# A change to a kernel

A Trainium2 kernel in Tile. Each change is traced through the code before it is run; then its result is given, and at the end why.

## The inputs

From the reference program:

~~~python
kernel_name = 'mk_decoder_preln_d2_seqx_r4_3b2358'
~~~

The reference program's inputs, by name, type and shape:

~~~text
x: float32 [16, 112, 512]
ctx_2048: float32 [16, 375, 512]
mask_BxSx4224_bf0: bool [16, 112, 1056]
L0_attn_weight_qkv: float32 [768, 512]
L0_attn_weight_proj: float32 [512, 512]
L0_xattn_ln_w: float32 [512]
L0_xattn_ln_b: float32 [512]
L0_xattn_wq: float32 [2048, 512]
L0_xattn_wq_scale: float32 []
L0_xattn_q_in_scale: float32 [512]
L0_xattn_wqx: float32 [2048, 512]
L0_xattn_wqx_scale: float32 []
L0_xattn_qx_in_scale: float32 [512]
L0_xattn_wk: float32 [1024, 512]
L0_xattn_wk_scale: float32 []
L0_xattn_k_in_scale: float32 [512]
L0_xattn_wv: float32 [1024, 512]
L0_xattn_wv_scale: float32 []
L0_xattn_v_in_scale: float32 [512]
L0_xattn_w_kv_x: float32 [2048, 512]
L0_xattn_qln_w: float32 [128]
L0_xattn_qln_b: float32 [128]
L0_xattn_kln_w: float32 [128]
L0_xattn_kln_b: float32 [128]
L0_xattn_qxln_w: float32 [128]
L0_xattn_qxln_b: float32 [128]
L0_xattn_kxln_w: float32 [128]
L0_xattn_kxln_b: float32 [128]
L0_xattn_wproj: float32 [512, 4096]
L0_xattn_proj_w_scale: float32 []
L0_xattn_proj_in_scale: float32 []
L0_xattn_proj_smooth: float32 [4096]
L0_ffn_gate_w: float32 [512, 8]
L0_ffn_w1: float32 [8, 512, 448]
L0_ffn_w2: float32 [8, 448, 512]
L0_ffn_w3: float32 [8, 512, 448]
L0_ffn_sw1: float32 [512, 448]
L0_ffn_sw2: float32 [448, 512]
L0_ffn_sw3: float32 [512, 448]
L0_ffn_expert_bias: float32 [8]
L1_attn_Wq: float32 [512, 512]
L1_attn_bq: float32 [512]
L1_attn_Wk: float32 [512, 512]
L1_attn_bk: float32 [512]
L1_attn_Wv: float32 [512, 512]
L1_attn_bv: float32 [512]
L1_attn_Wo: float32 [512, 512]
L1_attn_bo: float32 [512]
L1_xattn_wq: float32 [512, 512]
L1_xattn_wk: float32 [512, 512]
L1_xattn_wv: float32 [512, 512]
L1_xattn_wo: float32 [512, 512]
L1_ffn_W_up: float32 [2048, 512]
L1_ffn_W_gate: float32 [2048, 512]
L1_ffn_W_down: float32 [512, 2048]
~~~

## The kernel

This version passes the check below. Parts that the changes do not touch are left out, as marked.

~~~python
import math
from contextlib import ExitStack, contextmanager
import concourse.bass as bass
import concourse.tile as tile
from concourse import mybir
from concourse._compat import with_exitstack
from concourse.masks import make_identity
F32 = mybir.dt.float32
F32R = mybir.dt.float32r
BF16 = mybir.dt.bfloat16
U16 = mybir.dt.uint16
I32 = mybir.dt.int32
# ... lines 13 to 17 left out
P = 128
B, S, D = 16, 112, 512
SC = 375
CC = 125
NCH = 3
KC = D // P
# ... lines 24 to 26 left out
E, HID = 8, 448
HC = 112
MOE_WIDTHS = (KC * HID, KC * HID, 4 * D)
MT = (2 * B * S + E * (P - 1)) // P
# ... lines 31 to 33 left out
EPS = 1e-5
# ... lines 35 to 42 left out
class Ctx:
    @contextmanager
    def stage(self, name, **banks):
        pool = lambda n, **kw: self.tc.tile_pool(name=n, bufs=1, reuse_waits="tile", **kw)
        with pool(f"ps_{name}", space=PSUM) as self.psum, pool(name) as wk:
            self.banks = banks
            yield wk
def chunks(slot, at, c, n, rows=P):
    return slot[:rows, at : at + c * n].rearrange("p (c n) -> p c n", c=c)
def new_piece(k, what, dt=F32):
    return k.wpool.tile([P, PIECE], dt, tag="w", name=f"w_{what}", bufs=PIECES)
def load_piece(k, what, src):
    piece = new_piece(k, what)
    k.nc.sync.dma_start(out=piece[:, : src.shape[-1]], in_=src)
    return piece
def load_pieces(k, what, src, widths):
    pieces, at = [], 0
# ... lines 60 to 63 left out
def row_stats(k, rows, t):
    nc, n = k.nc, len(rows)
    st = k.small.tile([t, n, 6], F32, tag="bn_st", name="bn_st")
    mv = k.small.tile([t, n, 2], F32, tag="bn_mv", name="bn_mv")
    rs = k.small.tile([t, n], F32, tag="bn_rs", name="bn_rs")
# ... lines 69 to 73 left out
def normalize(k, dst, src, mv, rs, i):
    k.nc.vector.tensor_scalar(
        dst, src, mv[:, i, 0:1], rs[:, i : i + 1], ALU.subtract, ALU.mult
    )
def transposed(k, src, t):
    ps = k.psum.tile([P, KC, t], F32, tag="tr", name="ps_xt", bufs=k.banks["tr"])
    for c in range(KC):
        k.nc.tensor.transpose(ps[:, c, :], src[:, c * P : (c + 1) * P], k.ident[:t, :t])
    return ps
def block_xt(k, wk, rows, t):
    nc = k.nc
    xt = wk.tile([P, KC, len(rows) * t], F32, tag="xt", name="xt", bufs=1)
    mv, rs = row_stats(k, rows, t)
    for i, r in enumerate(rows):
        xn = wk.tile([t, D], F32, tag="xn", name="xn", bufs=2)
# ... lines 89 to 91 left out
class NarrowQuad:
    def __init__(self, k, wk, t, q, keys, v, dst, scale):
        self.k, self.wk, self.t, self.q, self.keys, self.v = k, wk, t, q, keys, v
        self.dst, self.scale = dst, scale
    def scores(self):
        k, nc, t, wk = self.k, self.k.nc, self.t, self.wk
        ps = k.psum.tile([t, 4, 512], F32, tag="quad", name="ps_s", bufs=1)
        for j in range(4):
            nc.tensor.matmul(
                ps[:, j, : 4 * t], k.ident_bf[:t, :t], bc(k.mask.unsqueeze(1), [t, 4, t]),
                start=True, stop=False,
            )
        for r in range(4):
            for j in range(4):
                rows = slice(32 * j, 32 * j + 32)
                nc.tensor.matmul(
                    ps[:, j, r * t : (r + 1) * t], self.q(r)[rows], self.keys(r)[rows],
                    start=False, stop=r == 3,
                )
        mx = k.small.tile([t, 4, 4], F32, tag="nq_m", name="nq_m")
        nc.vector.tensor_reduce(
            mx, ps[:, :, : 4 * t].rearrange("p j (r c) -> p j r c", r=4), AX.X, ALU.max
        )
        nc.vector.tensor_scalar(mx, mx, -self.scale, None, ALU.mult)
        self.pr = []
        for r in range(4):
            sums = k.small.tile([t, 4], F32, tag="nq_s", name="nq_s")
            pr = wk.tile([t, 4, t], F32, tag="pr", name="pr", bufs=6)
            for j in range(4):
                nc.scalar.activation(
                    pr[:, j, :], ps[:, j, r * t : (r + 1) * t], AF.Exp, bias=mx[:, j, r : r + 1],
                    scale=self.scale, accum_out=sums[:, j : j + 1],
                )
            nc.vector.reciprocal(sums, sums)
            nc.gpsimd.tensor_tensor(pr, pr, bc(sums.unsqueeze(2), [t, 4, t]), ALU.mult)
            self.pr.append(pr)
    def transpose_probs(self, r):
        k, nc, t = self.k, self.k.nc, self.t
        ps = k.psum.tile([t, 4, t], F32, tag="tr", name="ps_pt", bufs=1)
        for j in range(4):
            nc.tensor.transpose(ps[:, j, :], self.pr[r][:, j, :], k.ident[:t, :t])
        self.pt = self.wk.tile([t, 4, t], F32, tag="ptt", name="ptt", bufs=2)
        nc.scalar.copy(self.pt, ps)
    def values(self, r):
        k, nc, t = self.k, self.k.nc, self.t
        if r == 0:
            self.av = k.psum.tile([P, 4, t], F32, tag="acc", name="ps_av", bufs=1)
        for j in range(4):
            nc.tensor.matmul(
                self.av[32 * j : 32 * j + 32, r, :], self.v(r, j), self.pt[:, j, :],
                start=True, stop=True,
            )
        if r == 3:
            nc.vector.tensor_copy(self.dst, self.av)
def narrow_attention(k, blocks):
    for step in blocks[0].before():
        step()
    todo, after = [], []
    for i, block in enumerate(blocks):
        todo += blocks[i + 1].before() if i + 1 < len(blocks) else []
        for group in range(block.groups):
            share = -(-len(todo) // (block.groups - group))
            quad = block.quad(group)
            quad.scores()
            for r in range(4):
                for _ in range(share // 4 + (r < share % 4)):
                    if todo:
                        todo.pop(0)()
                if r == 0 and after:
                    after.pop(0)()
                quad.transpose_probs(r)
                quad.values(r)
            after.append(lambda block=block, group=group: block.after(group))
    after.pop(0)()
# ... lines 166 to 176 left out
def out_rows(k, at, w, i, t, nk=KC):
    po = k.psum.tile([t, D], F32, tag="mm", name="ps_o", bufs=k.banks["mm"])
# ... lines 179 to 183 left out
class Attn0Block:
    def __init__(self, k, wk, first, groups):
        self.k, self.wk, self.first, self.groups = k, wk, first, groups
        self.rows = chunks(new_piece(k, "rows"), 0, GB, D)
        for i in range(groups):
            n = first + i
            k.nc.scalar.dma_start(
                out=self.rows[:, i, :], in_=k.a["x_sb"][n * P : (n + 1) * P, :]
            )
        self.rows = [self.rows[:, i, :] for i in range(groups)]
        self.at = {}
    def before(self):
        k, wk, nc, n = self.k, self.wk, self.k.nc, self.groups * P
        w0, w1, _ = k.weights["attn0"]
# ... lines 198 to 204 left out
        def wide(dst, w):
            ps = k.psum.tile([P, 512], F32, tag="mm", name="ps_q", bufs=2)
            for c in range(KC):
                nc.tensor.matmul(ps[:, :n], w[:, c], self.xt[:, c, :n], start=c == 0, stop=c == 3)
            nc.vector.tensor_copy(dst, ps[:, :n])
        def queries(g):
            wide(self.qt[:, g, :n], wq[:, :, g * P : (g + 1) * P])
        def values(i):
            pv = k.psum.tile([P, P], F32, tag="mm", name="ps_v", bufs=2)
            for c in range(KC):
                nc.tensor.matmul(
                    pv, self.xt[:, c, i * P : (i + 1) * P], wv[:, c, :], start=c == 0, stop=c == 3
                )
            nc.scalar.copy(self.vn[:, i, :], pv)
        return (
            [start, lambda: wide(self.kt[:, :n], wkk)]
            + [lambda g=g: queries(g) for g in range(4)]
            + [lambda i=i: values(i) for i in range(self.groups)]
            + ([lambda: first_weights(k, wk)] if self.first == GB else [])
        )
    def quad(self, i):
        self.at[i] = self.wk.tile([P, KC, P], F32, tag="at", name="at", bufs=2)
        tok = slice(i * P, (i + 1) * P)
# ... lines 228 to 231 left out
    def after(self, i):
        k, n = self.k, self.first + i
        po = out_rows(k, self.at[i], chunks(k.weights["attn0"][2], 0, KC, 512), 0, P)
        k.nc.vector.tensor_tensor(self.rows[i], self.rows[i], po, ALU.add)
        k.nc.sync.dma_start(out=k.x_dram[n * P : (n + 1) * P, :], in_=self.rows[i])
        last = n == B * S // P - 1
        for m in ([n - 1] if n else []) + ([n] if last else []):
            k.nc.sync.dma_start(
                out=k.x[m * P // B : (m + 1) * P // B],
# ... lines 241 to 247 stand in the diff
        mask = causal_mask(k, wk, P)
        m3 = mask.rearrange("p (a b) -> p a b", b=16)
        nc.gpsimd.affine_select(
            out=m3, in_=m3, pattern=[[16, 8], [0, 16]], compare_op=ALU.is_ge, fill=NEG,
            base=15, channel_multiplier=-1,
        )
        mask_to_bf(k, wk, mask)
        narrow_attention(
            k, [Attn0Block(k, wk, i, min(GB, total - i)) for i in range(0, total, GB)]
        )
def scaled_shift(k, dst, src, at):
    k.nc.scalar.activation(
        dst, src, AF.Identity, bias=k.vec[:, at + 1 : at + 2], scale=k.vec[:, at : at + 1]
    )
def rsqrt(k, dst, src, scale, bias):
    nc, n = k.nc, src.free_size()
    nc.gpsimd.tensor_scalar(dst, src, scale, bias, ALU.mult, ALU.add)
# ... lines 265 to 275 stand in the diff
    nc.vector.tensor_tensor(t, y, m, ALU.add)
    nc.gpsimd.tensor_tensor(dst, t, m, ALU.subtract)
class Weights:
    PARTS = {
        "self": (
            (0, 0, 512, 0, True), (1, 0, 256, 4, True), (1, 1024, 256, 8, False),
            (2, 0, 512, None, False),
        ),
        "cross": ((0, 0, 512, 12, True), (1, 0, 512, None, False)),
    }
# ... lines 286 to 302 stand in the diff
        n = heads.shape[1]
        mean = k.small.tile([P, 16], F32, tag="w_mean", name="w_mean")[:, :n]
# ... lines 305 to 327 stand in the diff
def two_parts(k, out, lhs, w, first=True, last=True):
    n = w[0].shape[1]
    for c in range(n):
        for i in range(2):
            k.nc.tensor.matmul(
# ... lines 333 to 377 stand in the diff
        for i in (1, 2):
            two_parts(k, pkv[:, 2 * i - 2 : 2 * i, :], lambda c: xq[:, i, c, :], self.w.get(i))
        self.v = wk.tile([S, 2, P], F32, tag="v", name="v", bufs=4)
        sq = wk.tile([S, 6, P], F32, tag="sq", name="sq", bufs=1)
        var = k.small.tile([S, 6], F32, tag="su_v", name="su_v")
        self.qk = wk.tile([S, 6, P], F32, tag="qk", name="qk", bufs=2)
        nc.scalar.activation(sq[:, :4], pq, AF.Square)
        nc.vector.tensor_reduce(var[:, :4], sq[:, :4], AX.X, ALU.add)
        nc.scalar.activation(sq[:, 4:], pkv[:, :2, :], AF.Square)
        nc.vector.tensor_reduce(var[:, 4:], sq[:, 4:], AX.X, ALU.add)
        rsqrt(k, var, var, 1.0 / P, EPS)
        for at, n, ps in ((0, 4, pq), (4, 2, pkv[:, :2, :])):
            nc.vector.tensor_tensor(
                self.qk[:, at : at + n], ps, bc(var[:, at : at + n].unsqueeze(2), [S, n, P]),
                ALU.mult,
            )
        nc.scalar.copy(self.v, pkv[:, 2:, :])
    def transpose(self):
        k, wk, nc = self.k, self.wk, self.k.nc
# ... lines 397 to 417 stand in the diff
            nc.scalar.activation(
                self.pr[:, h, :], ps[:, h, :], AF.Exp, bias=mx[:, h : h + 1], scale=scale,
                accum_out=sums[:, h : h + 1],
            )
        nc.vector.reciprocal(sums, sums)
# ... lines 423 to 436 stand in the diff
                start=True, stop=True,
            )
        self.o = smooth_fp8(k, wk, av, 4 * self.q)
# ... lines 440 to 446 stand in the diff
    o = wk.tile([P, 4, S], F32R, tag="r8_o", name="r8_o", bufs=2)
# ... lines 448 to 454 stand in the diff
    order, then = [], 0
    for b in range(B):
        order.append((0, b))
        while then < (b - 2) * 11 // 13:
            order.append((1, then))
            then += 1
    order += [(1, b) for b in range(then, B)]
# ... lines 462 to 500 stand in the diff
    mx = k.small.tile([t, 1], F32, tag="ex_m", name="ex_m", bufs=4)
    nc.vector.tensor_reduce(mx, src, AX.X, ALU.max)
    nc.vector.tensor_scalar(mx, mx, -scale, None, ALU.mult)
    nc.scalar.activation(dst, src, AF.Exp, bias=mx, scale=scale, accum_out=sums)
class CrossUnit:
    def __init__(self, k, wk, q, b, w):
        self.k, self.wk, self.q, self.b, self.w = k, wk, q, b, w
        self.xq = wk.tile([P, KC, S], F32R, tag="xq", name="xq", bufs=2)
        k.nc.sync.dma_start(out=self.xq.bitcast(F32), in_=k.xx_dram[b])
        self.ct = wk.tile([P, KC, SC], F32, tag="ct", name="ct", bufs=2)
        k.nc.sync.dma_start(out=self.ct, in_=k.a["ctx_t"][b])
    def normed(self, dst, src):
        k, nc = self.k, self.k.nc
        t, n = src.shape[:2]
        sq = self.wk.tile([P, 4, P], F32, tag="sq", name="sq", bufs=2)[:t, :n]
        var = k.small.tile([P, n], F32, tag=f"cu_v{n}", name="cu_v")[:t]
        nc.scalar.activation(sq, src, AF.Square)
        nc.vector.tensor_reduce(var, sq, AX.X, ALU.add)
        rsqrt(k, var, var, 1.0 / P, EPS)
        nc.vector.tensor_tensor(dst, src, bc(var.unsqueeze(2), [t, n, P]), ALU.mult)
    def queries(self):
        k, wk = self.k, self.wk
        pq = k.psum.tile([S, 4, P], F32, tag="mm", name="ps_q", bufs=3)
        two_parts(k, pq, lambda c: self.xq[:, c, :], self.w.get(0))
        self.qn = wk.tile([S, 4, P], F32, tag="qn", name="qn", bufs=1)
        self.normed(self.qn, pq)
    def keys_values(self, ch):
        k, wk, nc = self.k, self.wk, self.k.nc
        w = chunks(self.w.kv, 0, KC, 512)
        if ch == 0:
            self.kn = wk.tile([CC, NCH, 2, P], F32, tag="kn", name="kn", bufs=1)
            self.vn = wk.tile([CC, NCH, 2, P], F32, tag="vn", name="vn", bufs=2)
        pkv = k.psum.tile([CC, 4, P], F32, tag="mm", name="ps_kv", bufs=3)
        for c in range(KC):
            nc.tensor.matmul(
                pkv, self.ct[:, c, ch * CC : (ch + 1) * CC], w[:, c, :], start=c == 0, stop=c == 3
            )
        self.normed(self.kn[:, ch], pkv[:, 0:2, :])
        nc.scalar.copy(self.vn[:, ch], pkv[:, 2:4, :])
    def transpose(self):
        k, wk, nc = self.k, self.wk, self.k.nc
        self.qt = wk.tile([P, 4, S], F32, tag="qt", name="qt", bufs=2)
        ps = k.psum.tile([P, 4, S], F32, tag="tr", name="ps_t", bufs=2)
        for h in range(4):
            nc.tensor.transpose(ps[:, h, :], self.qn[:, h, :], k.ident[:S, :S])
        scaled_shift(k, self.qt, ps, V_QXLN)
        self.kt = wk.tile([P, 2, SC], F32, tag="kt", name="kt", bufs=2)
        for g in range(2):
            ps = k.psum.tile([P, NCH, CC], F32, tag="tr", name="ps_t", bufs=2)
            for ch in range(NCH):
                nc.tensor.transpose(ps[:, ch, :], self.kn[:, ch, g, :], k.ident[:CC, :CC])
            scaled_shift(k, self.kt[:, g, :], ps.rearrange("p a b -> p (a b)"), V_KXLN)
    def scores(self, heads):
        k, wk, nc = self.k, self.wk, self.k.nc
        if heads[0] == 0:
            self.pr = wk.tile([S, 4, SC], F32, tag="pr", name="pr", bufs=2)
        sums = k.small.tile([S, 2], F32, tag="cx_s", name="cx_s")
        for i, h in enumerate(heads):
            ps = k.psum.tile([S, SC], F32, tag="sc", name="ps_s", bufs=2)
            nc.tensor.matmul(ps, self.qt[:, h, :], self.kt[:, h // 2, :], start=True, stop=True)
            exp_rows(k, self.pr[:, h, :], ps, 1.0 / math.sqrt(P), sums[:, i : i + 1])
        nc.vector.reciprocal(sums, sums)
        for i, h in enumerate(heads):
            pr = self.pr[:, h, :]
            nc.vector.tensor_scalar(pr, pr, sums[:, i : i + 1], None, ALU.mult)
    def transpose_probs(self):
        k, wk, nc = self.k, self.wk, self.k.nc
        self.pt = wk.tile([CC, NCH, 4, S], F32, tag="pt", name="pt", bufs=2)
        for ch in range(NCH):
            ps = k.psum.tile([CC, 4, S], F32, tag="tr", name="ps_pt", bufs=2)
            for h in range(4):
                nc.tensor.transpose(
                    ps[:, h, :], self.pr[:, h, ch * CC : (ch + 1) * CC], k.ident[:S, :S]
                )
            nc.scalar.copy(self.pt[:, ch], ps)
    def values(self):
        k, wk, nc = self.k, self.wk, self.k.nc
        av = k.psum.tile([P, 4, S], F32, tag="sc", name="ps_av", bufs=2)
        for g in range(2):
            for ch in range(NCH):
                nc.tensor.matmul(
                    av[:, 2 * g : 2 * g + 2, :], self.vn[:, ch, g, :],
                    self.pt[:, ch, 2 * g : 2 * g + 2, :], start=ch == 0, stop=ch == NCH - 1,
                )
        self.o = smooth_fp8(k, wk, av, 16 + 4 * self.q)
    def output(self):
        add_output(self.k, self.b, self.o, self.w.get(1))
def stage_fp8_cross(k):
    with k.stage("s2b", mm=3, tr=2, sc=2, acc=1) as wk:
        units = []
        for n in range(4 * B + 2):
            q, b = divmod(n, B)
            new = last = None
            if q < 4:
                if b == 0:
                    w = k.next_w
                new = CrossUnit(k, wk, q, b, w)
                units.append(new)
                new.queries()
                new.keys_values(0)
            if 0 < n <= 4 * B:
                last = units[n - 1]
                last.scores((0, 1))
            if new:
                new.keys_values(1)
            if last:
                last.scores((2, 3))
            if new:
                new.keys_values(2)
            if last:
                last.transpose_probs()
            if n > 1:
                units[n - 2].output()
            if last:
                last.values()
# ... lines 616 to 622 stand in the diff
    nc = k.nc
    gw = wk.tile([P, KC, E], F32, tag="gw", name="gw")
    nc.sync.dma_start(out=gw, in_=k.a["L0_ffn_gate_w"].rearrange("(c p) e -> p c e", p=P))
    bias = wk.tile([S, E], F32, tag="gbias", name="gbias")
    nc.sync.dma_start(out=bias, in_=k.a["gate_bias"].partition_broadcast(S))
    sh = [S, B, E]
    new = lambda n: wk.tile(sh, F32, tag=n, name=n)
    one = lambda n: wk.tile([S, B], F32, tag=n, name=n)
    io, s, bs, c = (new(f"g_{n}") for n in ("io", "s", "bs", "c"))
# ... lines 632 to 636 left out
    ps = k.psum.tile(sh, F32, tag="acc", name="ps_g", bufs=1)
# ... lines 638 to 645 left out
    nc.vector.tensor_tensor(s, ps, wide(m), ALU.subtract)
# ... lines 647 to 649 left out
    nc.vector.tensor_tensor(s, s, wide(d), ALU.mult)
    nc.vector.tensor_tensor(bs, s, bc(bias.unsqueeze(1), sh), ALU.add)
    hot, gate = [], []
    for i in range(2):
        nc.vector.tensor_reduce(m, bs, AX.X, ALU.max)
        nc.vector.tensor_tensor(c, bs, wide(m), ALU.is_equal)
        nc.vector.scalar_tensor_tensor(c, c, -64.0, io, ALU.mult, ALU.add)
        nc.vector.tensor_reduce(d, c, AX.X, ALU.min)
        eq, g = new(f"g_eq{i}"), one(f"g_g{i}")
        nc.vector.tensor_tensor(eq, c, wide(d), ALU.is_equal)
        if i == 0:
            nc.vector.scalar_tensor_tensor(bs, eq, NEG, bs, ALU.mult, ALU.add)
        nc.vector.tensor_tensor(c, s, eq, ALU.mult)
        nc.vector.tensor_reduce(g, c, AX.X, ALU.add)
        hot.append(eq)
        gate.append(g)
    return hot, gate
def prefix(k, wk, x, n, tag):
    step, i = 1, 0
    while step < n:
        y = wk.tile(list(x.shape), F32, tag=f"{tag}{i % 2}", name=tag)
        k.nc.vector.tensor_copy(y[:, :step], x[:, :step])
        k.nc.vector.tensor_tensor(y[:, step:], x[:, step:], x[:, : n - step], ALU.add)
        x, step, i = y, 2 * step, i + 1
    return x
def routes(k, wk, hot, gate):
    nc = k.nc
    sh = [S, B, E]
    new = lambda n, shape, dt=F32: wk.tile(shape, dt, tag=n, name=n)
    sel = new("g_c", sh)
    nc.vector.tensor_tensor(sel, hot[0], hot[1], ALU.add)
    lower, ones = new("lower", [S, S]), new("ones", [S, S])
# ... lines 682 to 686 left out
    within = k.psum.tile(sh, F32, tag="acc", name="ps_w", bufs=1)
    nc.tensor.matmul(within, lower, sel, start=True, stop=True)
    rank = new("g_s", sh)
    nc.vector.tensor_copy(rank, within)
    per_b = k.psum.tile(sh, F32, tag="acc", name="ps_b", bufs=1)
    nc.tensor.matmul(per_b, ones, sel, start=True, stop=True)
    tot = new("g_tot", sh)
# ... lines 694 to 696 left out
    steps = new("g_st", [S, B])
# ... lines 698 to 700 left out
    over = new("g_over", [S, E, B])
# ... lines 702 to 705 left out
    nt = new("g_nt", [S, E])
    nc.vector.tensor_reduce(nt, over, AX.X, ALU.add)
    end = prefix(k, wk, nt, E, "g_end")
    first = new("g_first", [S, E])
    nc.vector.tensor_tensor(first, end, nt, ALU.subtract)
    tiles = new("g_ti", [S, MT])
    nc.gpsimd.iota(
        tiles, pattern=[[1, MT]], base=0, channel_multiplier=0, allow_small_or_imprecise_dtypes=True
    )
    past = new("g_past", [1, MT, E])
# ... lines 716 to 718 left out
    exp_f, exp_i = new("g_ef", [1, MT]), new("g_ei", [1, MT], I32)
# ... lines 720 to 729 left out
    tab = k.psum.tile([P, 2, MT], F32, tag="acc", name="ps_tab", bufs=1)
    slots = []
    for i in range(2):
# ... lines 733 to 742 left out
        slot = new(f"g_slot{i}", [S, B], I32)
        nc.vector.scalar_tensor_tensor(slot, t, float(P), pos, ALU.mult, ALU.add)
        slots.append(slot)
        what = new(f"g_what", [S, B, 2, MT])
        at = what[:, :, 0, :]
# ... lines 748 to 778 left out
def shared_expert(k, wk, xt, g):
# ... lines 780 to 783 left out
    for f in range(4):
        cols = slice(f * HC, (f + 1) * HC)
        p1 = k.psum.tile([HC, NT], F32, tag="sc", name="ps_1", bufs=2)
        p3 = k.psum.tile([HC, NT], F32, tag="mm", name="ps_3", bufs=3)
# ... lines 788 to 797 left out
        po = k.psum.tile([S, D], F32, tag="mm", name="ps_o", bufs=3)
# ... lines 799 to 810 left out
    p1 = k.psum.tile([P, HID], F32, tag="sc", name="ps_1", bufs=2)
    p3 = k.psum.tile([P, HID], F32, tag="mm", name="ps_3", bufs=3)
# ... lines 813 to 818 left out
    nc.scalar.activation(sl, p1, AF.Silu, scale=gate)
# ... lines 820 to 824 left out
    ps = k.psum.tile([HC, 4, P], F32, tag="tr", name="ps_ht", bufs=2)
# ... lines 826 to 829 left out
    po = k.psum.tile([P, D], F32, tag="mm", name="ps_y", bufs=3)
# ... lines 831 to 835 left out
def stage_moe(k):
    nc = k.nc
    with k.stage("s3", mm=3, tr=2, sc=2, acc=1) as wk:
        xt = wk.tile([P, KC, B * S], F32, tag="xts", name="xts")
        for g in range(NB):
            rows = [k.x[:, g * GB + i, :] for i in range(GB)]
            mv, rs = row_stats(k, rows, S)
            for i in range(GB):
                b = g * GB + i
                xn = wk.tile([P, D], F32, tag="row", name="xn", bufs=5)[:S]
# ... lines 846 to 849 left out
        idx, weight, slots, expert = routes(k, wk, hot, gate)
        for g in range(NB // 2):
            shared_expert(k, wk, xt, g)
        for j in range(MT):
            e = nc.sync.value_load(expert[:, j : j + 1], min_val=0, max_val=E - 1)
            src = k.a["moe_w"][bass.ds(e, 1)].rearrange("o p n -> (o p) n")
# ... lines 856 to 863 left out
        for what in ("attn1", "cross1"):
# ... lines 865 to 870 left out
class Attn1Block:
    def __init__(self, k, wk, g, rows):
        self.k, self.wk, self.g, self.groups, self.bias = k, wk, g, GB, rows
        self.at = {}
    def before(self):
        k, wk, nc = self.k, self.wk, self.k.nc
# ... lines 877 to 886 left out
            ps = k.psum.tile([P, NT], F32, tag="mm", name="ps_q", bufs=2)
# ... lines 888 to 895 left out
        def values(i):
            self.vn[i] = wk.tile([S, D], F32, tag="vn", name="vn", bufs=7)
            pv = out_rows(k, self.xt, wv, i, S)
            nc.vector.tensor_tensor(self.vn[i], pv, self.bias[:, 0, :], ALU.add)
# ... lines 900 to 906 left out
        self.at[i] = self.wk.tile([P, KC, S], F32, tag="at", name="at", bufs=2)
# ... lines 908 to 924 left out
def stage_cross1(k):
    nc = k.nc
    wq, wkk, wv, wo = (chunks(w, 0, KC, D) for w in k.weights["cross1"])
    scale = 1.0 / math.sqrt(D)
    with k.stage("s5", mm=3, tr=2, sc=2, acc=1) as wk:
        k.ternary.scales(wk)
        todo = [(q, m) for q in (0, 1) for m in range(3)]
        for g in range(NB):
# ... lines 933 to 937 left out
                    pp = k.psum.tile([P, NT], F32, tag="mm", name="ps_p", bufs=3)
# ... lines 939 to 944 left out
            for i in range(GB):
# ... lines 946 to 957 left out
                ps = k.psum.tile([S, SC + S], F32, tag="sc", name="ps_s", bufs=2)
# ... lines 959 to 966 left out
                pr = wk.tile([S, SC + S], F32, tag="pr", name="pr", bufs=2)
# ... lines 968 to 971 left out
                pt = k.psum.tile([CC, 4, S], F32, tag="tr", name="ps_pt", bufs=2)
# ... lines 973 to 980 left out
                av = k.psum.tile([P, KC, S], F32, tag="acc", name="ps_av", bufs=1)
                for f in range(KC):
                    cols = slice(f * P, (f + 1) * P)
# ... lines 984 to 990 left out
                at = wk.tile([P, KC, S], F32, tag="at", name="at", bufs=2)
# ... lines 992 to 994 left out
class Ternary:
    def __init__(self, k, pool):
        self.k, self.w = k, {}
        self.sums = pool.tile([P, 3, FQ], F32, tag="t_sums", name="t_sums")
        self.s = pool.tile([P, 3], F32, tag="t_s", name="t_s")
        self.half = pool.tile([P, 2, 3], F32, tag="t_half", name="t_half")
    def part(self, q, m):
        return self.k.a["ffn_w"][q][:, PIECE * m : PIECE * (m + 1)]
# ... lines 1003 to 1012 left out
        pt = self.k.psum.tile([P, 3], F32, tag="acc", name="ps_tot", bufs=1)
# ... lines 1014 to 1029 left out
def stage_ffn(k):
    nc, t = k.nc, k.ternary
    with k.stage("s6", mm=3, tr=2, sc=2, acc=1) as wk:
        todo = [(q, m) for q in (2, 3) for m in range(3)]
        for g in range(NB):
            rows = [k.x[:, g * GB + i, :] for i in range(GB)]
            xt = wk.tile([P, 2, KC, NT], F32R, tag="xt", name="xt", bufs=2)
            mv, rs = row_stats(k, rows, S)
            for i, r in enumerate(rows):
                xn = wk.tile([S, D], F32, tag="xn", name="xn", bufs=2)
                normalize(k, xn, r, mv, rs, i)
                ps = k.psum.tile([P, KC, S], F32, tag="sc", name="ps_xt", bufs=2)
                for c in range(KC):
                    nc.tensor.transpose(ps[:, c, :], xn[:, c * P : (c + 1) * P], k.ident[:S, :S])
                tok = slice(i * S, (i + 1) * S)
                halves(k, xt[:, 0, :, tok], xt[:, 1, :, tok], ps)
            out = [
                k.psum.tile([S, D], F32, tag="mm" if i < 3 else "acc", name="ps_o", bufs=3 if i < 3 else 1)
                for i in range(GB)
            ]
            def down(n, h):
                q, f = divmod(n, 4)
                wd = chunks(t.w[q, 2], 0, 4, D)
                for i in range(GB):
                    for part in range(2):
                        nc.tensor.matmul(
                            out[i], h[:, part, i * S : (i + 1) * S], wd[:, f, :],
                            start=n == 0 and part == 0, stop=n == 4 * FQ - 1 and part == 1,
                        )
            for n in range(4 * FQ):
                q, f = divmod(n, 4)
                if todo and f == 0:
                    for m in range(3):
                        w = wk.tile([P, 2048], F32, tag="tern", name="tern", bufs=2)
                        t.load(wk, *todo.pop(0), w)
                cols = slice(f * P, (f + 1) * P)
                pu = k.psum.tile([P, NT], F32, tag="sc", name="ps_u", bufs=2)
                pg = k.psum.tile([P, NT], F32, tag="tr", name="ps_g", bufs=2)
                for m, pp in enumerate((pu, pg)):
                    w = chunks(t.w[q, m], 0, KC, 512)
                    for c in range(KC):
                        for part in range(2):
                            nc.tensor.matmul(
                                pp, w[:, c, cols], xt[:, part, c, :],
                                start=c == 0 and part == 0, stop=c == 3 and part == 1,
                            )
                sl = wk.tile([P, NT], F32, tag="sl", name="sl", bufs=2)
                nc.scalar.activation(sl, pu, AF.Silu, scale=t.s[:, 0:1])
                hf = wk.tile([P, NT], F32, tag="hf", name="hf", bufs=2)
                nc.vector.scalar_tensor_tensor(hf, pg, t.s[:, 1:2], sl, ALU.mult, ALU.mult)
# ... lines 1080 to 1085 left out
            for i in range(GB):
                b = g * GB + i
                xo = wk.tile([S, D], F32, tag="xo", name="xo", bufs=2)
                nc.vector.scalar_tensor_tensor(
                    xo, out[i], t.s[:S, 2:3], k.x[:, b, :], ALU.mult, ALU.add
                )
                nc.sync.dma_start(out=k.out[b], in_=xo)
STAGES = (
# ... lines 1094 to 1097 left out
def program(ctx: ExitStack, tc: tile.TileContext, a, out):
    nc = tc.nc
    k = Ctx()
    k.tc, k.nc, k.a, k.out, k.weights = tc, nc, a, out, {}
    const = ctx.enter_context(tc.tile_pool(name="const", bufs=1))
    k.wpool = ctx.enter_context(tc.tile_pool(name="weights", bufs=1))
    k.small = ctx.enter_context(tc.tile_pool(name="small", bufs=3))
    dram = ctx.enter_context(tc.tile_pool(name="dram", bufs=1, space=DRAM))
    k.x_dram = dram.tile([B * S, D], F32, tag="x_dram", name="x_dram")
    k.xn_dram = dram.tile([B * S, D], F32, tag="xn_dram", name="xn_dram")
    k.y_dram = dram.tile([MT * P, D], F32, tag="y_dram", name="y_dram")
    k.xq_dram = dram.tile([B, P, 3, KC, S], F32, tag="xq_dram", name="xq_dram")
    k.yx_dram = dram.tile([B, P, KC, S], BF16, tag="yx_dram", name="yx_dram")
# ... lines 1111 to 1123 left out
    k.c_proj = const.tile([P, 1], F32, tag="c_proj", name="c_proj")
    nc.vector.tensor_tensor(
        k.c_proj, k.scal[:, S_PIN : S_PIN + 1], k.scal[:, S_PW : S_PW + 1], ALU.mult
    )
    k.ternary = Ternary(k, const)
    k.x = const.tile([P, B, D], F32, tag="x", name="x")[:S]
    k.minus_half = const.tile([P, 1], F32, tag="mhalf", name="mhalf")
    nc.gpsimd.memset(k.minus_half, -0.5)
    k.q_gain, k.q_bias, k.w_cols = (
        const.tile([P, 16], F32, tag=n, name=n) for n in ("q_gain", "q_bias", "w_cols")
    )
    four = lambda v: v.rearrange("p (v c) -> p v c", v=4)
    for dst, at in ((k.q_gain, V_LNW), (k.q_bias, V_LNB)):
        row = bc(k.vec[:, at : at + KC].unsqueeze(1), [P, 4, KC])
        nc.vector.tensor_tensor(four(dst), four(k.r_ins), row, ALU.mult)
    nc.vector.tensor_tensor(
        four(k.w_cols), four(k.vec[:, V_INS : V_INS + 16]),
# ... lines 1141 to 1148 stand in the diff
    def kxm(w):
        n, kk = w.shape
        return w.T.reshape(kk // P, P, n).transpose(1, 0, 2)
    def pack(*parts):
        return np.concatenate([w.reshape(P, -1) for w in parts], axis=1)
    qkv = i["L0_attn_weight_qkv"].reshape(4, 192, D)
    q0, k0, v0 = (qkv[:, lo:hi].reshape(-1, D) for lo, hi in ((0, 128), (128, 160), (160, 192)))
    q0 = q0.reshape(4, 4, 32, D).transpose(1, 0, 2, 3).reshape(D, D)
    o0 = i["L0_attn_weight_proj"].reshape(D, 4, 4, 32).transpose(0, 2, 1, 3).reshape(D, D)
# ... lines 1158 to 1167 left out
    def cross_w(q):
        kv = np.concatenate([four(wkv[:1024], q), four(wkv[1024:], q)])
        at = 2048 + 512 * q
        return pack(kxm(four(i["L0_xattn_wqx"], q)), kxm(kv), kxm(wproj[:, at : at + 512]))
    def ffn_w(q):
        return pack(kxm(four(up, q)), kxm(four(gate, q)), kxm(down[:, 512 * q : 512 * (q + 1)]))
    cols = [i["L0_xattn_ln_w"], i["L0_xattn_ln_b"]]
    cols += [i[f"L0_xattn_{n}_in_scale"] for n in ("q", "k", "v", "qx")]
    cols += [i[f"L0_xattn_{n}ln_{x}"] for n in ("q", "k", "qx", "kx") for x in "wb"]
    cols += [i["L0_xattn_proj_smooth"], i["L1_attn_bq"], i["L1_attn_bk"]]
    scalars = ("wq_scale", "wk_scale", "wv_scale", "wqx_scale", "proj_in_scale", "proj_w_scale")
    got = {
        "x_sb": i["x"].transpose(1, 0, 2).reshape(B * S, D),
# ... lines 1181 to 1186 left out
        "vecs": np.concatenate([v.reshape(-1, P).T for v in cols], axis=1),
# ... lines 1188 to 1191 left out
    for what, names in (("attn1", "attn_W"), ("cross1", "xattn_w")):
        got[f"{what}_w"] = np.stack([kxm(i[f"L1_{names}{n}"]).reshape(P, -1) for n in "qkvo"])
    def expert_w(w1, w3, w2):
        w2 = np.pad(w2.reshape(4, HC, D).transpose(1, 0, 2), ((0, P - HC), (0, 0), (0, 0)))
# ... lines 1196 to 1201 left out
def kernel(**inputs):
# ... lines 1203 to 1205 left out
    arrays = laid_out({n: np.asarray(v) for n, v in inputs.items()})
# ... lines 1207 to 1211 left out
    out = nc.dram_tensor("out", (B, S, D), F32, kind="ExternalOutput").ap()
# ... lines 1213 to 1216 left out
~~~

## The check

Each version is built for the chip and then run in the instruction-level simulator with its race detector on. The run must end, and the outputs must be finite and agree with the reference within bounds. A version can fail by a data race, a semaphore race, a deadlock, NaN or inf, wrong values, a read of memory that it has not written, or a refusal by the build. The simulator fills memory that was never written with NaN and refuses most reads of bytes that still belong to an earlier tile. Tile gives a tile its slot at its first write; tiles of one tag take their slots in the order in which the code first writes them, while other ready work may be reordered; a deadlock over slots is found when the kernel is built.

## Change 1, to the kernel above

~~~diff
--- before.py
+++ after.py
@@ -241,7 +241,7 @@
                 in_=k.x_dram[m * P : (m + 1) * P, :].rearrange("(s b) d -> s b d", b=B),
             )
 def first_weights(k, wk):
-    k.next_w = [Weights(k, "self", 0, wk)]
+    k.next_w = [Weights(k, "self", 0, wk).step(12)]
 def stage_attn0(k):
     nc, total = k.nc, B * S // P
     with k.stage("s1", mm=2, tr=1, acc=1, quad=4) as wk:
@@ -265,11 +265,11 @@
     nc.gpsimd.tensor_tensor(
         dst, dst, bc(k.minus_half[: dst.shape[0]], [dst.shape[0], n]), ALU.pow
     )
-def round_fp8(k, wk, y, dst):
+def round_fp8(k, wk, y, dst, tag="r8"):
     nc = k.nc
     n = y.shape[1]
-    m = wk.tile([P, n, S], BF16, tag="r8_m", name="r8_m", bufs=2)
-    t = wk.tile([P, n, S], BF16, tag="r8_t", name="r8_t", bufs=2)
+    m = wk.tile([P, n, S], BF16, tag=f"{tag}_m", name="r8_m", bufs=2)
+    t = wk.tile([P, n, S], BF16, tag=f"{tag}_t", name="r8_t", bufs=2)
     nc.vector.tensor_scalar(y, y, FP8_MAX, -FP8_MAX, ALU.min, ALU.max)
     nc.vector.tensor_scalar(m.bitcast(U16), y.bitcast(U16), 0x7F80, None, ALU.bitwise_and)
     nc.vector.tensor_scalar(m, m, 2.0**-6, 1.5 * 2.0**4, ALU.max, ALU.mult)
@@ -286,17 +286,27 @@
     def __init__(self, k, what, q, wk):
         self.parts, self.raw = self.PARTS[what], 2 if what == "cross" and q else 3
         src = k.a[f"{what}_w"][q].rearrange("p (m n) -> p m n", n=PIECE)
+        self.hi, self.lo, self.todo = {}, {}, []
         if what == "cross":
-            self.kv = load_piece(k, "kv", src[:, 1])
-            for c in range(4):
-                self.center(k, self.kv[:, 512 * c : 512 * c + 256])
-        self.hi, self.lo = [], []
+            self.todo.append((0, lambda: self.keys_values(k, src[:, 1])))
         for n, m in enumerate((0, 2) if what == "cross" else range(3)):
-            self.hi.append(new_piece(k, what, F32R))
-            self.lo.append(new_piece(k, what, F32R))
             for part in self.parts:
                 if part[0] == n:
-                    self.part(k, wk, src[:, m], *part)
+                    for first in range(0, 4 * part[2], 512):
+                        self.todo.append(
+                            (n, lambda m=m, part=part, first=first: self.part(
+                                k, wk, what, src[:, m], first, *part
+                            ))
+                        )
+    def keys_values(self, k, src):
+        self.kv = load_piece(k, "kv", src)
+        for c in range(4):
+            self.center(k, self.kv[:, 512 * c : 512 * c + 256])
+    def step(self, count, pieces=3):
+        while count and self.todo and self.todo[0][0] < pieces:
+            self.todo.pop(0)[1]()
+            count -= 1
+        return self
     @staticmethod
     def center(k, w):
         nc, heads = k.nc, w.rearrange("p (h d) -> p h d", d=P)
@@ -305,23 +315,22 @@
         nc.vector.tensor_reduce(mean, heads, AX.X, ALU.add)
         nc.vector.tensor_scalar(mean, mean, 1.0 / P, None, ALU.mult)
         nc.vector.tensor_tensor(heads, heads, bc(mean.unsqueeze(2), [P, n, P]), ALU.subtract)
-    def part(self, k, wk, src, n, at, width, scale, centered):
+    def part(self, k, wk, what, src, first, n, at, width, scale, centered):
         nc = k.nc
-        for first in range(0, 4 * width, 512):
-            raw = wk.tile([P, 512], F32, tag="raw", name="raw", bufs=self.raw)
-            cols = slice(at + first, at + first + 512)
-            nc.sync.dma_start(out=raw, in_=src[:, cols])
-            for i in range(0, 512, width):
-                c = (first + i) // width
-                col = k.c_proj if scale is None else k.w_cols[:, scale + c : scale + c + 1]
-                nc.scalar.activation(
-                    raw[:, i : i + width], raw[:, i : i + width], AF.Copy, scale=col
-                )
-            if centered:
-                self.center(k, raw)
-            hi, lo = self.hi[n][:, cols], self.lo[n][:, cols]
-            nc.scalar.copy(hi, raw)
-            nc.gpsimd.tensor_tensor(lo, raw, hi.bitcast(F32), ALU.subtract)
+        if n not in self.hi:
+            self.hi[n], self.lo[n] = new_piece(k, what, F32R), new_piece(k, what, F32R)
+        raw = wk.tile([P, 512], F32, tag="raw", name="raw", bufs=self.raw)
+        cols = slice(at + first, at + first + 512)
+        nc.sync.dma_start(out=raw, in_=src[:, cols])
+        for i in range(0, 512, width):
+            c = (first + i) // width
+            col = k.c_proj if scale is None else k.w_cols[:, scale + c : scale + c + 1]
+            nc.scalar.activation(raw[:, i : i + width], raw[:, i : i + width], AF.Copy, scale=col)
+        if centered:
+            self.center(k, raw)
+        hi, lo = self.hi[n][:, cols], self.lo[n][:, cols]
+        nc.scalar.copy(hi, raw)
+        nc.gpsimd.tensor_tensor(lo, raw, hi.bitcast(F32), ALU.subtract)
     def get(self, part):
         n, at, width = self.parts[part][:3]
         return [chunks(w, at, 4, width) for w in (self.hi[n], self.lo[n])]
@@ -333,45 +342,58 @@
                 out, lhs(c), w[i][:, c, :], start=first and c == 0 and i == 0,
                 stop=last and c == n - 1 and i == 1,
             )
-def quantize(k, wk, b):
-    nc = k.nc
-    x = k.x[:, b, :]
-    st = k.small.tile([S, 6], F32, tag="qz_st", name="qz_st")
-    mv = k.small.tile([S, 2], F32, tag="qz_mv", name="qz_mv")
-    rs = k.small.tile([S, 1], F32, tag="qz_rs", name="qz_rs")
-    nc.vector.bn_stats(st, x)
-    nc.vector.bn_aggr(mv, st)
-    rsqrt(k, rs, mv[:, 1:2], 1.0 + EPS, EPS * EPS)
-    xn = wk.tile([S, D], F32, tag="xn", name="xn", bufs=2)
-    nc.vector.tensor_scalar(xn, x, mv[:, 0:1], rs, ALU.subtract, ALU.mult)
-    ps = transposed(k, xn, S)
-    xq = wk.tile([P, 3, KC, S], F32R, tag="xq", name="xq", bufs=3)
-    for first, n in ((0, 2), (2, 1), (3, 1)):
-        y = wk.tile([P, n * KC, S], BF16, tag="r8_y", name="r8_y", bufs=3)
-        for i in range(n * KC):
-            at = KC * first + i
-            nc.scalar.activation(
-                y[:, i, :], ps[:, i % KC, :], AF.Identity, bias=k.q_bias[:, at : at + 1],
-                scale=k.q_gain[:, at : at + 1],
-            )
-        if first < 3:
+class Quantized:
+    def __init__(self, k, wk, b):
+        self.k, self.wk, self.b = k, wk, b
+    def normalize(self):
+        k, nc = self.k, self.k.nc
+        x = k.x[:, self.b, :]
+        st = k.small.tile([S, 6], F32, tag="qz_st", name="qz_st")
+        mv = k.small.tile([S, 2], F32, tag="qz_mv", name="qz_mv")
+        rs = k.small.tile([S, 1], F32, tag="qz_rs", name="qz_rs")
+        nc.vector.bn_stats(st, x)
+        nc.vector.bn_aggr(mv, st)
+        rsqrt(k, rs, mv[:, 1:2], 1.0 + EPS, EPS * EPS)
+        self.xn = self.wk.tile([S, D], F32, tag="xn", name="xn", bufs=1)
+        nc.vector.tensor_scalar(self.xn, x, mv[:, 0:1], rs, ALU.subtract, ALU.mult)
+    def scaled(self):
+        k, wk, nc = self.k, self.wk, self.k.nc
+        ps = transposed(k, self.xn, S)
+        self.y = []
+        for first, n in ((0, 2), (2, 1), (3, 1)):
+            y = wk.tile([P, n * KC, S], BF16, tag=f"y_{first}", name="y", bufs=1)
+            for i in range(n * KC):
+                at = KC * first + i
+                nc.scalar.activation(
+                    y[:, i, :], ps[:, i % KC, :], AF.Identity, bias=k.q_bias[:, at : at + 1],
+                    scale=k.q_gain[:, at : at + 1],
+                )
+            self.y.append(y)
+        nc.sync.dma_start(out=k.yx_dram[self.b], in_=y)
+    def rounded(self):
+        k, wk = self.k, self.wk
+        xq = wk.tile([P, 3, KC, S], F32R, tag="xq", name="xq", bufs=2)
+        for first, n in ((0, 2), (2, 1)):
             to = xq[:, first : first + n].rearrange("p v c s -> p (v c) s")
-            round_fp8(k, wk, y, to)
-        else:
-            nc.sync.dma_start(out=k.yx_dram[b], in_=y)
-    nc.sync.dma_start(out=k.xq_dram[b], in_=xq.bitcast(F32))
+            round_fp8(k, wk, self.y[first // 2], to, "q8")
+        k.nc.sync.dma_start(out=k.xq_dram[self.b], in_=xq.bitcast(F32))
+        return xq
+def quantized(k, wk, b):
+    xq = wk.tile([P, 3, KC, S], F32R, tag="xq_again", name="xq", bufs=2)
+    k.nc.sync.dma_start(out=xq.bitcast(F32), in_=k.xq_dram[b])
     return xq
 def quantize_cross(k, wk, b):
-    y = wk.tile([P, KC, S], BF16, tag="r8_y", name="r8_y", bufs=3)
+    y = wk.tile([P, KC, S], BF16, tag="r8_y", name="r8_y", bufs=2)
     k.nc.sync.dma_start(out=y, in_=k.yx_dram[b])
-    xq = wk.tile([P, KC, S], F32, tag="xqx", name="xqx", bufs=2)
+    xq = wk.tile([P, KC, S], F32, tag="xqx", name="xqx", bufs=1)
     round_fp8(k, wk, y, xq)
     k.nc.sync.dma_start(out=k.xx_dram[b], in_=xq)
 class SelfUnit:
-    def __init__(self, k, wk, q, b, w, xq):
-        self.k, self.wk, self.q, self.b, self.w, self.xq = k, wk, q, b, w, xq
-    def project(self):
-        k, wk, nc, xq = self.k, self.wk, self.k.nc, self.xq
+    def __init__(self, k, wk, q, b):
+        self.k, self.wk, self.q, self.b = k, wk, q, b
+    def project(self, w, xq):
+        k, wk, nc = self.k, self.wk, self.k.nc
+        self.w = w
         pq = k.psum.tile([S, 4, P], F32, tag="mm", name="ps_q", bufs=3)
         two_parts(k, pq, lambda c: xq[:, 0, c, :], self.w.get(0))
         pkv = k.psum.tile([S, 4, P], F32, tag="mm", name="ps_kv", bufs=3)
@@ -397,21 +419,21 @@
         self.qt = wk.tile([P, 4, S], F32, tag="qt", name="qt", bufs=2)
         self.kt = wk.tile([P, 2, S], F32, tag="kt", name="kt", bufs=2)
         for dst, h0, n, at in ((self.qt, 0, 4, V_QLN), (self.kt, 4, 2, V_KLN)):
-            ps = k.psum.tile([P, n, S], F32, tag="tr", name="ps_t", bufs=2)
+            ps = k.psum.tile([P, n, S], F32, tag="sc", name="ps_t", bufs=k.banks["sc"])
             for h in range(n):
                 nc.tensor.transpose(ps[:, h, :], self.qk[:, h0 + h, :], k.ident[:S, :S])
             scaled_shift(k, dst, ps, at)
     def scores(self):
         k, wk, nc = self.k, self.wk, self.k.nc
         scale = 1.0 / math.sqrt(P)
-        ps = k.psum.tile([S, 4, S], F32, tag="sc", name="ps_s", bufs=2)
+        ps = k.psum.tile([S, 4, S], F32, tag="sc", name="ps_s", bufs=k.banks["sc"])
         for h in range(4):
             nc.tensor.matmul(
                 ps[:, h, :], self.qt[:, h, :], self.kt[:, h // 2, :], start=True, stop=True
             )
         mx = k.small.tile([S, 4], F32, tag="su_m", name="su_m")
         sums = k.small.tile([S, 4], F32, tag="su_s", name="su_s")
-        self.pr = wk.tile([S, 4, S], F32, tag="pr", name="pr", bufs=3)
+        self.pr = wk.tile([S, 4, S], F32, tag="pr", name="pr", bufs=2)
         nc.vector.tensor_reduce(mx, ps, AX.X, ALU.max)
         nc.vector.tensor_scalar(mx, mx, -scale, None, ALU.mult)
         for h in range(4):
@@ -423,14 +445,14 @@
         nc.gpsimd.tensor_tensor(self.pr, self.pr, bc(sums.unsqueeze(2), [S, 4, S]), ALU.mult)
     def transpose_probs(self):
         k, wk, nc = self.k, self.wk, self.k.nc
-        ps = k.psum.tile([S, 4, S], F32, tag="tr", name="ps_pt", bufs=2)
+        ps = k.psum.tile([S, 4, S], F32, tag="sc", name="ps_pt", bufs=k.banks["sc"])
         for h in range(4):
             nc.tensor.transpose(ps[:, h, :], self.pr[:, h, :], k.ident[:S, :S])
         self.pt = wk.tile([S, 4, S], F32, tag="pt", name="pt", bufs=2)
         nc.scalar.copy(self.pt, ps)
     def values(self):
         k, wk, nc = self.k, self.wk, self.k.nc
-        av = k.psum.tile([P, 4, S], F32, tag="sc", name="ps_av", bufs=2)
+        av = k.psum.tile([P, 4, S], F32, tag="sc", name="ps_av", bufs=k.banks["sc"])
         for g in range(2):
             nc.tensor.matmul(
                 av[:, 2 * g : 2 * g + 2, :], self.v[:, g, :], self.pt[:, 2 * g : 2 * g + 2, :],
@@ -440,7 +462,7 @@
     def output(self):
         add_output(self.k, self.b, self.o, self.w.get(3))
 def smooth_fp8(k, wk, av, h0):
-    y = wk.tile([P, 4, S], BF16, tag="r8_y", name="r8_y", bufs=3)
+    y = wk.tile([P, 4, S], BF16, tag="r8_y", name="r8_y", bufs=2)
     k.nc.vector.tensor_tensor(
         y, av, bc(k.r_smooth[:, h0 : h0 + 4].unsqueeze(2), [P, 4, S]), ALU.mult
     )
@@ -448,7 +470,8 @@
     round_fp8(k, wk, y, o)
     return o
 def add_output(k, b, o, w):
-    acc = k.psum.tile([S, D], F32, tag="acc", name="ps_acc", bufs=1)
+    tag = "acc" if "acc" in k.banks else "sc"
+    acc = k.psum.tile([S, D], F32, tag=tag, name="ps_acc", bufs=k.banks[tag])
     two_parts(k, acc, lambda h: o[:, h, :], w)
     k.nc.vector.tensor_tensor(k.x[:, b, :], k.x[:, b, :], acc, ALU.add)
 def self_order():
@@ -462,39 +485,43 @@
     return order + [(q, b) for q in (2, 3) for b in range(B)]
 def stage_fp8_self(k):
     nc = k.nc
-    with k.stage("s2a", mm=3, tr=2, sc=2, acc=1) as wk:
-        units, weights, order = [], k.next_w, self_order()
+    with k.stage("s2a", mm=3, tr=1, sc=4) as wk:
+        order = self_order()
         total = len(order)
-        for n in range(total + 3):
-            at = lambda i: units[n - i] if 0 <= n - i < total else None
-            if n < total:
-                q, b = order[n]
-                if q == 0:
-                    xq = quantize(k, wk, b)
-                else:
-                    xq = wk.tile([P, 3, KC, S], F32R, tag="xq", name="xq", bufs=3)
-                    nc.sync.dma_start(out=xq.bitcast(F32), in_=k.xq_dram[b])
-                units.append(SelfUnit(k, wk, q, b, weights[q], xq))
-                units[n].project()
-            if at(1):
-                at(1).scores()
-            if at(2):
-                at(2).transpose_probs()
-            if at(3):
-                at(3).output()
-                if n == 4:
-                    weights.append(Weights(k, "self", 1, wk))
-                q, b = order[n - 3]
-                if b == B - 1 and q < 3:
-                    weights.append(
-                        Weights(k, "self", q + 2, wk) if q < 2 else Weights(k, "cross", 0, wk)
-                    )
-                if q == 2:
-                    quantize_cross(k, wk, b)
-            if at(2):
-                at(2).values()
-            if at(0):
-                at(0).transpose()
+        units = [SelfUnit(k, wk, q, b) for q, b in order]
+        inputs = {n: Quantized(k, wk, b) for n, (q, b) in enumerate(order) if q == 0}
+        weights = k.next_w + [Weights(k, "self", q, wk) for q in (1, 2, 3)]
+        weights.append(Weights(k, "cross", 0, wk))
+        last = [order.index((q, B - 1)) for q in range(4)]
+        def at(n):
+            return units[n] if 0 <= n < total else None
+        with k.tc.manual_schedule(engines={mybir.EngineType.PE}):
+            for n in range(-2, total + 4):
+                if n + 2 in inputs:
+                    inputs[n + 2].normalize()
+                if n + 1 in inputs:
+                    inputs[n + 1].scaled()
+                if n >= -1 and n + 1 < total:
+                    new = inputs[n + 1].rounded() if n + 1 in inputs else quantized(k, wk, order[n + 1][1])
+                if at(n):
+                    units[n].project(weights[order[n][0]], xq)
+                xq = new if n >= -1 else None
+                if at(n - 1):
+                    units[n - 1].transpose()
+                if at(n - 2):
+                    units[n - 2].scores()
+                if at(n - 3):
+                    units[n - 3].transpose_probs()
+                if at(n - 4):
+                    units[n - 4].output()
+                if at(n - 3):
+                    units[n - 3].values()
+                weights[1].step(3)
+                for q in range(3):
+                    if n >= last[q]:
+                        weights[q + 2].step(3, 3 if n >= last[q] + 4 else 2)
+                if at(n - 4) and order[n - 4][0] == 2:
+                    quantize_cross(k, wk, order[n - 4][1])
         k.next_w = weights[-1]
 def exp_rows(k, dst, src, scale, sums):
     nc, t = k.nc, dst.shape[0]
@@ -616,7 +643,7 @@
             if new:
                 new.transpose()
             if b == 2 and q < 3:
-                k.next_w = Weights(k, "cross", q + 1, wk)
+                k.next_w = Weights(k, "cross", q + 1, wk).step(9)
             if b == 2 and q == 3:
                 k.weights["shared"] = load_pieces(k, "shared", k.a["shared_w"], MOE_WIDTHS)
 def gates(k, wk, xts):
@@ -1141,8 +1168,9 @@
         bc(k.scal[:, S_WQ : S_WQ + 4].unsqueeze(2), [P, 4, KC]), ALU.mult,
     )
     k.weights["attn0"] = load_pieces(k, "attn0", a["attn0_w"], (2048, 1024, 2048))
-    for stage in STAGES:
-        stage(k)
+    with tc.manual_schedule(engines={mybir.EngineType.SP}):
+        for stage in STAGES:
+            stage(k)
 def laid_out(i):
     import numpy as np
     c = np.ascontiguousarray
~~~

### Trace

1. Hunks in order.
 - `first_weights`: `Weights(...).step(12)`.
 - `round_fp8`: tag prefix for `_m`, `_t`.
 - `Weights.__init__`: fills `todo` with closures; pieces of tag "w" are made lazily.
 - `part`: one 512-column chunk per call, with its `raw` tile (3 slots in s2a).
 - `quantize` becomes `Quantized` (tags `xn`, `y_0`, `y_2`, `y_3`, `q8_m`, `q8_t`, `xq`) plus `quantized` (tag `xq_again`).
 - `SelfUnit`: weights and `xq` passed to `project`; PSUM tag "tr" becomes "sc"; `pr` 3 to 2.
 - `smooth_fp8`, `quantize_cross`: `r8_y` 3 to 2, `xqx` 2 to 1.
 - `add_output`: "acc" or "sc".
 - `stage_fp8_self`: banks mm=3, tr=1, sc=4; new loop, PE in written order.
 - `stage_fp8_cross`: `.step(9)`.
 - `program`: SP in written order for all stages.

2. Chunk counts. "self": n=0 gives `range(0, 2048, 512)` = 4, n=1 gives 2+2, n=2 gives 4, so 12. "cross": `keys_values` 1, then 4 and 4, so 9. `step(12)` and `step(9)` drain the lists. The lambdas bind `m`, `part` and `first`. `src` and `k` do not change after construction. The argument order `k, wk, what, src[:, m], first, *part` matches the signature.

3. PSUM: 3 + 1 + 4 = 8 banks. The tile `[P, KC, 112]` F32 is 1792 bytes, one bank. In s2a "acc" is absent, so `add_output` takes "sc" with 4 slots; in s2b "acc" is present. The banks fit.

4. Is `xq` handed over correctly? At n=-2, `new` is not read, since `xq = new if n >= -1 else None`. At n=-1, `new` is the input for unit 0, and n=0 projects with it. At n=67, `n + 1 < total` is false and `at(n)` is None beyond 63. At n=0, `new` is made before project reads the old `xq`, so two tiles of a tag are live, matching bufs=2. `Quantized.y` has one slot per tag: `scaled` for unit n+1 is followed by its `rounded` in the same trip. `xn` has one slot: `normalize` of n+2 precedes `scaled` of n+1 in text, but the second `xn` can be first written only after the first is read by the transposes for n+1. Of the two `xn`, those transposes wait only for the earlier, and the vector engine is not held to text order. `xn` of n+2 waits for transposes whose inputs are ready, so no cycle there.

5. The DRAM read-back: `quantized` for (1,0) at index 5 loads what `rounded` for (0,0) stored at n=-1. Tile tracks the `xq_dram` tile, so this is ordered.

6. Order positions. In `self_order`, (0,4) is index 4 and (1,0) is index 5. (0,15) follows fifteen of q=0 and ten of q=1, so index 25. (1,15) is 31, (2,15) is 47, (3,15) is 63. `last = [25, 31, 47, 63]`.

7. Weights for q=1 run 3 chunks at n=-2, -1, 0, 1: ready before n=5. W2 starts at n=25 with `pieces` 2: chunks 3, 3, 2, then at n=29 three and at n=30 one. It is needed at 32. It takes 4 pieces while W0 pieces 0 and 1 are free after `project` of unit 25; the third pair waits for n=29, where `output` of unit 25 stands before the step. W3 behaves likewise from 31. These balance: at most 12 pieces live.

8. Now the cross set from n=47. Its closures are tagged (0, kv), four with 0, four with 1, all below 2, so `step(3, 2)` runs all nine at n=47, 48, 49. Pieces needed: kv, hi0, lo0, hi1, lo1 = 5. Live then: W3, 6 pieces (used until 63 and its output), and W2 hi2, lo2, read by `self.w.get(3)` in `output` of unit 47, at n=51. Only W2 pieces 0 and 1, four slots, are free. The sum is 6 + 2 + 5 = 13.

9. Is `PIECES` at least 13? Its line is left out, but space bounds it. The old s2a pool in bytes per partition: xq 16128, xn 4096, r8_y 5376, r8_m and r8_t 7168, xqx 3584, raw 6144, sq 3072, v 4096, qk 6144, qt 3584, kt 1792, pr 5376, pt 3584, r8_o 3584. Total 73728, exactly 72 KiB. `k.x` is 16·512·4 = 32 KiB. A piece is 2048·4 = 8 KiB. With 13 pieces: 72 + 32 + 104 = 208 KiB before ident, vectors and the small pool. The Trainium skill's SBUF page leaves about 208 KiB usable, so 13 would not have fitted in the passing version. `stage_ffn` reads `t.w[q, m]` over all q and three m, which suggests 12. So `PIECES` is 12.

10. Space now: xq 10752 and xq_again 10752, xn 2048, y 3584, q8 7168, r8_m/t 3584, r8_y 1792, xqx 1792, and the rest 35584, total 77056 bytes (75.25 KiB). With 96 + 32 it is 203.25 KiB, leaving about 4.75 KiB for constants and small. Those are partly left out; tiles seen are at most a few hundred bytes each, so the fit is plausible but not closed.

11. Does the fifth piece merely wait? lo1 is first written by `nc.gpsimd.tensor_tensor(lo, raw, ...)` of the n=1 chunks, and needs the slot of W2 hi2 or lo2. Chunks: n=47 kv, 0a, 0b; n=48 0c, 0d, 1a; n=49 1b, 1c, 1d. Chunks 1a, 1b, 1c each hold a `raw` slot until their lo subtract, which has no destination slot. `raw` has 3 slots, so the DMA into `raw` for 1d cannot start. SP keeps text order, so the later DMAs, the `quantized` load at n=50 for order[51] among them, stay behind it.

12. Who frees W2 hi2/lo2? `units[47].output()` at n=51. PE keeps text order, and in that trip `project` of unit 51 stands first and reads the `xq` loaded at n=50, behind the blocked raw DMA. Cycle: lo1 slot → output(47) → project(51) → xq load → raw 1d → lo subtract of 1a → lo1 slot. Before the change the cross set was built only after the output that left all 6 free, so 6 + 5 = 11 sufficed.

13. Weighing: no value or ordering fault was found; the space sum is a lesser risk. With 12 pieces the cycle holds on every schedule, as both queues are fixed. The forecast is that the build reports a deadlock over slots in s2a.

Verdict before the run: it deadlocks (chance of passing: 13 in 100).

### Result

The version deadlocked.

~~~text
DeadlockException: Deadlock detected!
Tile w_cross_8129 (needed by I-8134, InstTensorTensor from kernel.py::333) is waiting for a slot of tag 'w' of pool 'weights' (bufs=12); all of that tag's slots are held by w_cross_7980, w_cross_7981, w_cross_8128, w_kv_7962, w_self_5943, w_self_5944, w_self_6163, w_self_6164, w_self_6300, w_self_6301, w_self_6631, w_self_6632.
Tile raw_8255 (needed by I-8256, InstDMACopy from kernel.py::324) is waiting for a slot of tag 'raw' (without tag= or offset=, a tile's tag is its name) of pool 's2a' (bufs=3); all of that tag's slots are held by raw_8130, raw_8245, raw_8250.
If the tiles on a line above must be live at the same time, raise bufs= for their tag or give some of them another tag.
  line 1241, in kernel: with tile.TileContext(nc) as tc:
~~~

## Trying a fix

Steps 8, 11 and 12 already found this. w_cross_8129 is lo1, w_cross_8128 is hi1, and w_self_5943/5944 are likely W2's third pair; raw_8255 is chunk 1d behind three held raws. The second cross pair has to wait for output(47), so the early limit becomes 1 for that set.

~~~diff
--- before.py
+++ after.py
@@ -520,5 +520,6 @@
                 for q in range(3):
                     if n >= last[q]:
-                        weights[q + 2].step(3, 3 if n >= last[q] + 4 else 2)
+                        early = 2 if q < 2 else 1
+                        weights[q + 2].step(3, 3 if n >= last[q] + 4 else early)
                 if at(n - 4) and order[n - 4][0] == 2:
                     quantize_cross(k, wk, order[n - 4][1])
~~~

Before n=51 the cross set now holds kv, hi0 and lo0: 6 + 2 + 3 = 11 of 12 slots. At n=51 output(47) stands before the step and frees two, so hi1 and lo1 fit; the nine chunks end at n=52, long before the stage ends. The self sets keep their limits. Risks are hidden faults: SP text order in later stages, the tight SBUF total, and values or races that the stopped build never tested. Chance of passing: 72 in 100.

The patched version passed the check.

The run confirms that an early limit of 1 for the cross set ends the deadlock in the check; the patched version was not run on a chip. It cures the fault. It gives up only the early loading of the second cross pair, which now starts at n=51. Raising `PIECES` alone is no way out by the sums of steps 9 and 10: a thirteenth piece of 8 KiB brings 203.25 KiB to 211.25 KiB, above the about 208 KiB that are usable. Which two `w_self` tiles of the message are W2's third pair is read from their numbers; that this pair is still live until `output` of unit 47 follows from the code, as step 8 counts.

## Why change 1 failed

The deciding rule is the check's: a tile gets its slot at its first write, and a slot comes free only after the last use of its earlier tile. Before the change, the cross set was built after the `output` that ended the third set's use, and neither SP nor PE was held to text order there.

On a chip. The build stops while the instructions are being ordered, so no program exists and nothing reaches a chip.

The trace in hindsight. The forecast was right. Steps 8, 11 and 12 decided it and hold. Recounting `self_order` gives 25, 31, 47 and 63, and the two pool totals give 73728 and 77056 bytes, as written. Step 9 inferred `PIECES` from space and `stage_ffn`, since its line is left out; the message's bufs=12 confirms it. Step 10 left open whether the stage fits with constants and the small pool. The patched version has the same tiles and passed, which settles that. The `xn` and `xq` handover of step 4 stands in it unchanged.

To carry over. When weights are loaded in advance in small steps while some queues are held to written order, count the live slots of the shared tag for each set separately. A set with one extra piece, such as kv here, can exceed a limit that the others just meet, and a blocked load then holds back the very work that would free a slot.
